# A change to a kernel

A Trainium2 kernel in raw Bass. Each change is traced through the code before it is run; then its result is given, and at the end why.

## The inputs

From the reference program:

~~~python
kernel_name = 'mk_flamingo_gated_d1_seqx_r8_996d9e'
~~~

The reference program's inputs, by name, type and shape:

~~~text
x: float32 [64, 128, 128]
ctx_768: float32 [64, 120, 96]
g_xattn: float32 [1]
g_ffn: float32 [1]
L0_xattn_Wq: float32 [128, 128]
L0_xattn_bq: float32 [128]
L0_xattn_Wk: float32 [96, 128]
L0_xattn_bk: float32 [128]
L0_xattn_Wv: float32 [96, 128]
L0_xattn_bv: float32 [128]
L0_xattn_Wo: float32 [128, 128]
L0_xattn_bo: float32 [128]
L0_ffn_n1_w: float32 [128]
L0_ffn_n2_w: float32 [128]
L0_ffn_wq: float32 [128, 128]
L0_ffn_wk: float32 [128, 128]
L0_ffn_wv: float32 [128, 128]
L0_ffn_wo: float32 [128, 128]
L0_ffn_qn_w: float32 [8]
L0_ffn_kn_w: float32 [8]
L0_ffn_gate_w: float32 [4, 128]
L0_ffn_e0_up: float32 [256, 128]
L0_ffn_e0_down: float32 [128, 256]
L0_ffn_e1_w1: float32 [256, 128]
L0_ffn_e1_w2: float32 [256, 128]
L0_ffn_e1_down: float32 [128, 256]
L0_ffn_e2_l1: float32 [256, 128]
L0_ffn_e2_l2: float32 [256, 256]
L0_ffn_e2_l3: float32 [256, 256]
L0_ffn_e2_l4: float32 [128, 256]
L0_ffn_e3_down: float32 [128, 128]
L0_ffn_e3_up: float32 [256, 128]
L0_ffn_e3_out: float32 [128, 256]
~~~

## The kernel

This version passes the check below. Parts that the changes do not touch are left out, as marked.

~~~python
from contextlib import ExitStack
import numpy as np
import concourse.bass as bass
from concourse import mybir
F32 = mybir.dt.float32
BF16 = mybir.dt.bfloat16
F32R = mybir.dt.float32r
ALU = mybir.AluOpType
ACT = mybir.ActivationFunctionType
AX = mybir.AxisListType
P = 128
SEQS = 64
KV = 120
DC = 96
H = 16
HD = 8
E = 4
HID = 256
KEEP = 32
UP = P - KEEP
G = 4
NG = SEQS // G
TOK = G * P
CT = G * KV
HT = 4
NT = H // HT
HALF = G // 2
VW = HD + 1
SPLIT = 3
HIGH_LOW = {"q": (0, 1, 0), "k": (0, 0, 1)}
LN_EPS = 1e-5
RMS_EPS = 1.1920929e-07
SCALE = float(HD) ** -0.5
MASKED = -1e30
F32_MAX = float(np.finfo(np.float32).max)
WCOLS = [("Wq", P), ("Wk", P), ("Wv", P), ("Wo", P), ("wqk", 2 * P), ("wv", P), ("wo", UP), ("gate", P),
# ... lines 37 to 39 left out
VCOLS = ["bq", "bk", "n1", "n2", "qn", "kn", "gx", "gf"]
ROWS = ["bv", "bo"]
M_FILLS = [("e1_w1", 0), ("e1_w2", 0), ("e1_w1", 1), ("e1_w2", 1), ("e2_l1", 0), ("e2_l1", 1), ("e0_up", 0), ("e0_up", 1),
           ("down", 1), ("e2_l2", 0), ("e2_l2", 1), ("down", 0), ("e3_down", 0), ("e2_l3", 0), ("e2_l3", 1),
           ("e3_up", 0), ("e3_up", 1), ("down", 2), ("down", 3)]
HID_AT = {"e1": 0, "e2_l1": 2, "e0_up": 4, "e2_l2": 0, "e3_down": 4, "e2_l3": 2, "e3_up": 0}
DOWN_OF = {0: "e0_up", 1: "e1", 2: "e2_l3", 3: "e3_up"}
RINGS = {"s1": ["s1a", "s1b"], "s2": ["s2a", "s2b"], "x": ["xa", "xb"], "pv": ["pv"], "t": ["t"]}
BANKS = [b for ring in RINGS.values() for b in ring]
def first_scores():
    tiles = {p: [(p, "s1", (b, c), "s1") for b in range(G) for c in range(NT)] for p in "AB"}
    fills = [("M", "fill", f, "x") for f in M_FILLS]
    between = {
        0: [("M", "squares", 0, None), ("B", "copy", 0, None)],
        1: [("M", "norm", 0, None), ("B", "norm", 0, None)],
        2: [("A", "base", 0, None), ("M", "xfT", 0, "x"), ("B", "hT", 0, "x"), ("A", "v", 0, "x")],
        3: [("M", "logits", 0, "x")],
        4: [("B", "qk", b, "x") for b in range(G)],
        5: [fills.pop(0), fills.pop(0)] + [("B", "squares", 0, None)],
        6: [fills.pop(0), fills.pop(0)] + [("B", "roots", 0, None)],
        7: [("B", "v", 0, "x"), fills.pop(0)],
        8: [("M", "gates", 0, None), fills.pop(0)],
        9: [("B", "scale", 0, None), ("B", "qT", 0, "x"), ("B", "kT", 0, "x")],
    }
    for i in range(10, len(tiles["A"])):
        between[i] = [fills.pop(0)]
    s = []
    for i, tile in enumerate(tiles["A"]):
        s += [tile] + between[i]
    s += [("A", "mT", 0, "x"), fills.pop(0)]
    left = len(fills)
    for i, tile in enumerate(tiles["B"]):
        s.append(tile)
        while fills and len(fills) > left * (len(tiles["B"]) - 3 - i) / (len(tiles["B"]) - 2):
            s.append(fills.pop(0))
    return s + fills + [("M", "store", 0, None), ("B", "mT", 0, "x")]
def second_scores():
    tiles = [(p, b, c) for half in range(G // HALF) for p in "AB" for b in range(half * HALF, (half + 1) * HALF) for c in range(NT)]
    later = {1: [("N", "load", 0, None), ("N", "norm", 0, None)], 6: [("N", "xT", 0, "x")], 9: [("N", "q", 0, "x")],
             11: [("N", "k", 0, "x")]}
    for i, (p, b, c) in enumerate(tiles):
        later.setdefault(i + 2, []).append((p, "pv", (b, c), "pv" if c == NT - 1 else None))
        if c == NT - 1:
            later.setdefault(i + 3, []).append((p, "oT", b, "t"))
            later.setdefault(i + 4, []).append((p, "nT", b, "x"))
            later.setdefault(i + 5, []).append((p, "wo", b, "x"))
            if p == "A" and b == G - 1:
                later.setdefault(i + 6, []).append(("A", "stats", 0, None))
    s = []
    for i in range(len(tiles) + 6):
        if i < len(tiles):
            p, b, c = tiles[i]
            s.append((p, "s2", (b, c), "s2"))
            if (p, b, c) == ("A", G - 1, NT - 1):
                s.append(("N", "stacks", 0, None))
        s += later.get(i, [])
    return s + [("B", "out", 0, None)]
def schedule_of_a_step():
    return first_scores() + second_scores()
SCHEDULE = schedule_of_a_step()
def bank_of_each_use():
    at, out = dict.fromkeys(RINGS, 0), {}
    for part, work, index, ring in SCHEDULE:
        if ring:
            out[part, work, index] = RINGS[ring][at[ring] % len(RINGS[ring])]
            at[ring] += 1
    return out
BANK = bank_of_each_use()
def uses_before(parts, key=None):
    n = dict.fromkeys(BANKS, 0)
    for part, work, index, ring in SCHEDULE:
        if (part, work, index) == key:
            break
        if ring and part in parts:
            n[BANK[part, work, index]] += 1
    return n
PARTS = "NABM"
RAMP = [(-1, "N"), (0, "NA"), (1, "NAB")]
LOOP = (2, NG - 1)
TAIL = [(NG - 1, "ABM"), (NG, "BM"), (NG + 1, "M")]
# ... lines 120 to 123 left out
        self.before = {k: uses_before(parts, k)[BANK[k]] for k in self.works if k in BANK}
        full = uses_before(PARTS)
        self.base = dict.fromkeys(BANKS, 0)
# ... lines 127 to 137 left out
    def group(self, part):
        return self.t + 1 - PARTS.index(part)
    def first(self, part):
        return self.parts != PARTS and self.group(part) == 0
    def fills(self, *key):
        return self.base[BANK[key]] + self.before[key] + 1
    def drains(self, sources, fill=None):
        uses = {}
        for key in sources:
            uses[BANK[key]] = max(uses.get(BANK[key], 0), self.before[key] + 1)
        if fill is not None:
            uses[BANK[fill]] = max(uses.get(BANK[fill], 0), self.before[fill])
        pairs = [(bank, self.base[bank] + n) for bank, n in uses.items()]
        return [(bank, n) for bank, n in pairs if not isinstance(n, int) or n > 0]
def run_steps(engine, step):
    for t, parts in RAMP:
        step(Step(t, parts))
    with engine.Fori(*LOOP) as t:
        step(Step(t, PARTS))
    for t, parts in TAIL:
        step(Step(t, parts))
def build(nc, x, ctxT, weights, vcols, rows, out):
    ctx = ExitStack()
    with ctx:
        def sb(name, shape, dt=F32):
            return ctx.enter_context(nc.sbuf_tensor(name, shape, dt))
        def sem(name):
            return ctx.enter_context(nc.semaphore(name))
        psum = {b: ctx.enter_context(nc.psum_tensor(f"ps_{b}", [P, 512], F32)) for b in BANKS}
        filled = {b: sem(f"filled_{b}") for b in BANKS}
        drained = {b: sem(f"drained_{b}") for b in BANKS}
        W = sb("W", [P, sum(n for _, n in WCOLS)])
        at, w = 0, {}
# ... lines 171 to 183 left out
        identb = sb("identb", [P, P], BF16)
        neg_half = sb("neg_half", [P, G])
        rms_eps = sb("rms_eps", [P, G])
        one = sb("one", [P, 1])
        lower = sb("lower", [P, E * E])
        above = sb("above", [P, 1, P], BF16)
        pick = {"A": sb("pickA", [P, KV], BF16), "B": sb("pickB", [P, P], BF16)}
        xt, xn, x1, xy, x2, ym = (sb(n, [P, G, P]) for n in ("xt", "xn", "x1", "xy", "x2", "ym"))
        hb = xn
        ctT = sb("ctT", [DC, CT])
        xnT, xfT = (sb(n, [P, TOK]) for n in ("xnT", "xfT"))
        hT = xnT
        keys = {"A": KV, "B": P}
        whole = sb("whole", [P, TOK])
        xf = whole[:].rearrange("p (b d) -> p b d", b=G)
        split = {o: sb("split_" + o, [P, 2, TOK], F32R) for o in "qk"}
        scratch = {p + o: nc.dram_tensor(f"scratch_{p}{o}", [P * SPLIT, TOK], F32, kind="Internal").ap() for p in "AB" for o in "qk"}
        qTb = {p: sb("qTb" + p, [P, TOK], BF16) for p in "AB"}
        kTb = {p: sb("kTb" + p, [P, G * keys[p]], BF16) for p in "AB"}
        qd = {p: sb("qd" + p, [P, NT, HT, TOK], F32R) for p in "AB"}
        kst = {p: sb("kst" + p, [P, NT, G * keys[p]], F32R) for p in "AB"}
        kd = {p: sb("kd" + p, [P, H, G * keys[p]], BF16) for p in "AB"}
        mr = {p: sb("mr" + p, [P, H, HALF, P], BF16) for p in "AB"}
        V = {p: sb("V" + p, [P, G, H, VW]) for p in "AB"}
        mpad = {p: sb("mpad" + p, [P, P]) for p in "AB"}
        mneg = {p: mpad[p][:, 0:G * H].rearrange("p (a h b) -> p a h b", a=G // HALF, h=H) for p in "AB"}
        mTb = {p: sb("mTb" + p, [G * H, P], BF16) for p in "AB"}
        qk = sb("qk", [P, G, 2 * P])
        rden = sb("rden", [P, H])
        on = sb("on", [P, P])
        onT = sb("onT", [P, P])
        hid = sb("hid", [P, 6, TOK])
        sq = hid[:, 2:4].rearrange("p a (b d) -> p (a b) d", d=2 * P)
        sqM = hid[:, 2].rearrange("p (b d) -> p b d", b=G)
        probs = hid[:, 0:4]
        th, tu = hid[:, 5], hid[:, 4]
        oT = hid[:, 4]
        stA, stB = sb("stA", [P, G, 6]), sb("stB", [P, G, 6])
        mvA, mvB = sb("mvA", [P, G, 2]), sb("mvB", [P, G, 2])
        veA, veB = sb("veA", [P, G]), sb("veB", [P, G])
        rsA = sb("rsA", [P, G])
        rB = sb("rB", [P, 6, G])
        hs, hr = sb("hs", [P, 2 * H * G]), sb("hr", [P, 2 * H * G])
# ... lines 227 to 230 left out
        gates = sb("gates", [P, G, E])
# ... lines 232 to 236 left out
        stacks_loaded = {p: sem("stacks_loaded" + p) for p in "AB"}
        m_loaded = {p: sem("m_loaded" + p) for p in "AB"}
        cast_ready = {p: sem("cast_ready" + p) for p in "AB"}
        split_ready = {o: sem("split_ready_" + o) for o in "qk"}
        split_stored = {o: sem("split_stored_" + o) for o in "qk"}
        a_stats, a_rstd, xn_ready, x1_base = (sem(n) for n in ("a_stats", "a_rstd", "xn_ready", "x1_base"))
        x1_copied, b_stats, b_pow, b_rs, hb_ready = (sem(n) for n in ("x1_copied", "b_stats", "b_pow", "b_rs", "hb_ready"))
        sq_ready, hs_ready, root_ready, hr_ready, qk_ready = (sem(n) for n in ("sq_ready", "hs_ready", "root_ready", "hr_ready", "qk_ready"))
        y_ready = sem("y_ready")
        m_sq, m_ms, m_r, xf_ready, y_copied = (sem(n) for n in ("m_sq", "m_ms", "m_r", "xf_ready", "y_copied"))
        gate_step, gate_exp, silu_tanh = (sem(n) for n in ("gate_step", "gate_exp", "silu_tanh"))
        rden_ready = sem("rden_ready")
        GROUP_KD, GROUP_STACKS, USE_STORED = 16 * H, 16 * 2 * HT, 16 * SPLIT
        def uses_of_split(st, part):
            g = st.group(part)
            if part == "M":
                return 2 * g + 4 if not isinstance(g, int) else 2 * NG if g == NG - 1 else min(2 * g + 4, 2 * NG - 1)
            if part == "N":
                return 0 if st.first("N") else 2 * g - 1
            return min(2 * g + 2, 2 * NG - 1) if isinstance(g, int) else 2 * g + 2
        SETUP_DVE, SETUP_POOL, SETUP_ACT = 1, 1, 1
        GATE_STEPS = 16
        block = ctx.enter_context(nc.Block())
        @block.sync
        def _(sp):
# ... lines 262 to 264 left out
            def store_split(st, part, to, o):
                n, g = uses_of_split(st, part), st.group(part)
                if not st.first(part):
                    sp.wait_ge(stacks_loaded[to], g * GROUP_STACKS)
                sp.wait_ge(split_ready[o], n * 2 + 2)
                width = G * keys[to] if o == "k" else TOK
                rows3 = scratch[to + o].rearrange("(p s) t -> p s t", s=SPLIT)
                for s in range(SPLIT):
                    sp.dma_start(rows3[:, s, 0:width], split[o][:, HIGH_LOW[o][s], 0:width].bitcast(F32)).then_inc(split_stored[o], 16)
            def load_stacks(st, part, to):
                n = uses_of_split(st, part)
                sp.wait_ge(split_stored["q"], n * USE_STORED + USE_STORED)
                sp.wait_ge(split_stored["k"], n * USE_STORED + USE_STORED)
                rows = HD * SPLIT
                for j in range(HT):
                    at = slice(32 * j, 32 * j + rows)
                    q, k = (scratch[to + o].rearrange("(c j r) t -> j r c t", j=HT, r=rows)[j] for o in "qk")
                    sp.dma_start(qd[to][at, :, j, :].bitcast(F32), q).then_inc(stacks_loaded[to], 16)
                    sp.dma_start(kst[to][at, :, :].bitcast(F32), k[:, :, 0:G * keys[to]]).then_inc(stacks_loaded[to], 16)
            def load_block_diagonal_keys(st, part, to):
                sp.wait_ge(cast_ready[to], st.group(part) * 2 + 2)
                for h in range(H):
                    r = slice(h * HD, h * HD + HD)
                    sp.dma_start(kd[to][r, h, :], kTb[to][r, :]).then_inc(kd_loaded[to], 16)
            def step(st):
                for part, work, index in st.works:
                    g = st.group(part)
                    if (part, work) == ("N", "load"):
                        if not st.first("N"):
                            sp.wait_ge(xn_ready, g)
                            sp.wait_ge(x1_base, g)
                            sp.wait_ge(filled[BANK["A", "v", 0]], st.fills("A", "v", 0))
                        sp.dma_start(xt[:], x[bass.ds(g * G, G), :, :].rearrange("b t d -> t b d")).then_inc(x_loaded, 16)
                        sp.dma_start(ctT[:], ctxT[:, bass.ds(g * CT, CT)]).then_inc(ctx_loaded, 16)
                    elif (part, work) == ("N", "k"):
# ... lines 300 to 311 left out
                        load_stacks(st, "B", "B")
                    elif work == "mT":
                        sp.wait_ge(drained[BANK[part, "mT", 0]], st.fills(part, "mT", 0))
                        sp.dma_start(mr[part][P - 1:P, :, :, :].rearrange("p h b q -> p (h b) q"),
                                     mTb[part][0:H * HALF, :]).then_inc(m_loaded[part], 16)
                    elif work == "s2" and index == (HALF - 1, NT - 1):
                        sp.wait_ge(filled[BANK[part, work, index]], st.fills(part, work, index))
                        sp.dma_start(mr[part][P - 1:P, :, :, :].rearrange("p h b q -> p (h b) q"),
                                     mTb[part][H * HALF:2 * H * HALF, :]).then_inc(m_loaded[part], 16)
            sp.wait_ge(setup_pool, SETUP_POOL)
            sp.wait_ge(setup_dve, SETUP_DVE)
            run_steps(sp, step)
        @block.gpsimd
        def _(pool):
            chain = [0]
            def link(ins):
                chain[0] += 1
                ins.then_inc(setup_pool_chain, 1)
                pool.wait_ge(setup_pool_chain, chain[0])
# ... lines 331 to 334 left out
            link(pool.memset(above[:], 0.0))
            link(pool.affine_select(out=above[:], in_=above[:], compare_op=ALU.is_ge, fill=MASKED, base=0,
                                    pattern=[[0, 1], [-1, P]], channel_multiplier=1))
            link(pool.tensor_copy(pick["B"][:], above[:, 0, :]))
            link(pool.affine_select(out=pick["B"][:], in_=pick["B"][:], compare_op=ALU.is_ge, fill=1.0,
                                    base=P - 2, pattern=[[0, P]], channel_multiplier=-1))
            link(pool.memset(pick["A"][:], 0.0))
            link(pool.affine_select(out=pick["A"][:], in_=pick["A"][:], compare_op=ALU.is_ge, fill=1.0,
                                    base=P - 2, pattern=[[0, KV]], channel_multiplier=-1))
            link(pool.memset(mr["A"][:], 0.0))
            link(pool.memset(mr["B"][:], 0.0))
            link(pool.affine_select(out=mr["B"][:].rearrange("p h b q -> p (h b) q"),
                                    in_=mr["B"][:].rearrange("p h b q -> p (h b) q"), compare_op=ALU.not_equal,
                                    fill=1.0, base=0, pattern=[[0, H * HALF], [-1, P]], channel_multiplier=1))
            link(pool.memset(neg_half[:], -0.5))
            link(pool.memset(rms_eps[:], RMS_EPS))
            link(pool.memset(one[:], 1.0))
# ... lines 352 to 362 left out
            def step(st):
                for part, work, index in st.works:
# ... lines 365 to 368 left out
                    elif (part, work) == ("M", "squares"):
                        pool.wait_ge(y_ready, g + 1)
                        pool.tensor_tensor(sqM, x2[:], x2[:], ALU.mult).then_inc(m_sq, 1)
                        if not st.first("M"):
                            pool.wait_ge(stored, g * 16)
                        pool.tensor_tensor(ym[:], xy[:], ones, ALU.mult).then_inc(y_copied, 1)
                    elif (part, work) == ("M", "norm"):
# ... lines 376 to 394 left out
                        pool.tensor_tensor(rB[:, 5], rB[:, 4], rB[:, 0], ALU.mult).then_inc(b_rs, 1)
                    elif (part, work) == ("A", "base"):
                        if not st.first("A"):
                            pool.wait_ge(hb_ready, g)
                            pool.wait_ge(x1_copied, g)
                        pool.wait_ge(x_loaded, g * 16 + 16)
                        pool.tensor_tensor(x1[:], xt[:], gxbo[:].rearrange("p (a d) -> p a d", a=1).to_broadcast([P, G, P]),
                                           ALU.add).then_inc(x1_base, 1)
                    elif (part, work) == ("B", "squares"):
                        for bank, n in st.drains([("B", "qk", b) for b in range(G)]):
                            pool.wait_ge(drained[bank], n)
                        if not st.first("B"):
                            pool.wait_ge(m_ms, g * 2 - 1)
                        pool.tensor_tensor(sq, qk[:], qk[:], ALU.mult).then_inc(sq_ready, 1)
                    elif (part, work) == ("M", "store"):
                        for bank, n in st.drains([("M", "fill", ("down", e)) for e in range(E)]):
                            pool.wait_ge(drained[bank], n)
# ... lines 412 to 415 left out
        def _(act):
# ... lines 417 to 431 left out
            def step(st):
                for part, work, index in st.works:
# ... lines 434 to 443 left out
                    elif (part, work) == ("M", "xfT"):
                        act.wait_ge(full, st.fills(*key))
                        nc.scalar.activation(xfT[:], bank[:], ACT.Identity, scale=col["n2"]).then_inc(done, 1)
                    elif (part, work) == ("B", "hT"):
                        act.wait_ge(full, st.fills(*key))
                        nc.scalar.activation(hT[:], bank[:], ACT.Identity, scale=col["n1"]).then_inc(done, 1)
                    elif (part, work) == ("B", "qk"):
                        act.wait_ge(full, st.fills(*key))
                        nc.scalar.activation(qk[:, index, :], bank[:, 0:2 * P], ACT.Copy).then_inc(done, 1)
                    elif (part, work) == ("B", "v"):
# ... lines 454 to 465 left out
                        nc.scalar.activation(lg[:, 3], lg[:, 2], ACT.Exp).then_inc(gate_exp, 1)
                    elif work == "mT":
                        act.wait_ge(full, st.fills(*key))
                        nc.scalar.activation(mTb[part][:], bank[0:G * H, 0:P], ACT.Copy).then_inc(done, 1)
                    elif work == "fill" and index[0] == "e1_w1":
                        if index[1]:
                            for b, n in st.drains([("M", "fill", ("e1_w1", index[1] - 1))]):
# ... lines 473 to 493 left out
        def _(dve):
            def statistics(src, stats_of, mv, ve, stats, g):
                for b in range(G):
                    ins = nc.vector.bn_stats(stats_of[:, b, :], src[:, b, :])
                ins.then_inc(stats, 1)
                dve.wait_ge(stats, g * 3 + 1)
                nc.vector.memset(sm[:, 4, 3:4], 0.0)
                for b in range(G):
                    ins = nc.vector.bn_aggr(mv[:, b, :], stats_of[:, b, :])
                ins.then_inc(stats, 1)
                dve.wait_ge(stats, g * 3 + 2)
                nc.vector.tensor_scalar(ve[:], mv[:, :, 1], LN_EPS, None, ALU.add).then_inc(stats, 1)
            def split_rows(st, part, to, o):
                key = (part, {"N": o, "B": o + "T"}[part], 0)
                width = G * keys[to] if o == "k" else TOK
                n = uses_of_split(st, part)
                if not isinstance(n, int) or n > 0:
                    dve.wait_ge(split_stored[o], n * USE_STORED)
                dve.wait_ge(drained[BANK[key]], st.fills(*key))
                nc.vector.tensor_copy(split[o][:, 0, 0:width], whole[:, 0:width]).then_inc(split_ready[o], 1)
                dve.wait_ge(split_ready[o], n * 2 + 1)
                nc.vector.tensor_tensor(split[o][:, 1, 0:width], whole[:, 0:width], split[o][:, 0, 0:width].bitcast(F32),
                                        ALU.subtract).then_inc(split_ready[o], 1)
            def step(st):
                for part, work, index in st.works:
# ... lines 519 to 530 left out
                        for b, n in st.drains([("A", "wo", b) for b in range(G)]):
                            dve.wait_ge(drained[b], n)
                        statistics(x1, stB, mvB, veB, b_stats, g)
                    elif (part, work) == ("B", "norm"):
                        if not st.first("B"):
                            dve.wait_ge(xf_ready, g)
                        dve.wait_ge(b_rs, g + 1)
                        for b in range(G):
                            nc.vector.tensor_scalar(x2[:, b, :], x1[:, b, :], mvB[:, b, 0:1], rB[:, 0, b:b + 1],
                                                    ALU.subtract, ALU.mult)
                            ins = nc.vector.tensor_scalar(hb[:, b, :], x1[:, b, :], mvB[:, b, 0:1], rB[:, 5, b:b + 1],
                                                          ALU.subtract, ALU.mult)
                        ins.then_inc(hb_ready, 1)
                    elif (part, work) == ("M", "squares"):
                        dve.wait_ge(m_sq, g + 1)
                        nc.vector.tensor_reduce(ssM[:], sqM, AX.X, ALU.add).then_inc(m_ms, 1)
                        dve.wait_ge(m_ms, g * 2 + 1)
                        nc.vector.tensor_scalar(msM[:], ssM[:], 1.0 / P, RMS_EPS, ALU.mult, ALU.add).then_inc(m_ms, 1)
                    elif (part, work) == ("M", "norm"):
                        dve.wait_ge(split_ready["k"], uses_of_split(st, "M") * 2)
                        dve.wait_ge(m_r, g + 1)
                        for b in range(G):
                            ins = nc.vector.tensor_scalar(xf[:, b, :], x2[:, b, :], rM[:, b:b + 1], None, ALU.mult)
# ... lines 554 to 562 left out
                                V["A"][0:KV, b, :, 0:HD], bank[0:KV, b * P:(b + 1) * P].rearrange("p (h d) -> p h d", h=H),
                                bv[0:KV, :].rearrange("p (h d) -> p h d", h=H), ALU.add)
                        ins.then_inc(done, 1)
                    elif (part, work) == ("B", "roots"):
                        dve.wait_ge(sq_ready, g + 1)
                        nc.vector.tensor_reduce(hs[:], sq.rearrange("p b (h d) -> p (b h) d", d=HD), AX.X, ALU.add)\
                            .then_inc(hs_ready, 1)
                        dve.wait_ge(hs_ready, g * 2 + 1)
                        nc.vector.tensor_scalar(hs[:], hs[:], 1.0 / HD, RMS_EPS, ALU.mult, ALU.add).then_inc(hs_ready, 1)
# ... lines 572 to 586 left out
                    elif work == "s1":
                        b, c = index
                        k = keys[part]
                        dve.wait_ge(full, st.fills(*key))
                        nc.vector.tensor_reduce(mneg[part][:, b // HALF, c * HT:(c + 1) * HT, b % HALF],
                                                bank[:, 0:HT * k].rearrange("p (h k) -> p h k", h=HT),
                                                AX.X, ALU.max, negate=True).then_inc(done, 1)
                    elif work == "fill" and index[0] == "e1_w2":
# ... lines 595 to 621 left out
                    elif work == "oT":
                        dve.wait_ge(full, st.fills(*key))
                        v = bank[:].rearrange("p (h e) -> p h e", h=H)
                        nc.vector.reciprocal(rden[:].rearrange("p (h a) -> p h a", a=1), v[:, :, HD:VW]).then_inc(rden_ready, 1)
                        dve.wait_ge(rden_ready, st.fills(*key))
                        nc.vector.tensor_tensor(on[:].rearrange("p (h d) -> p h d", h=H), v[:, :, 0:HD],
                                                rden[:].rearrange("p (h a) -> p h a", a=1).to_broadcast([P, H, HD]),
                                                ALU.mult).then_inc(done, 1)
# ... lines 630 to 648 left out
                def link(ins):
                    ins.then_inc(gate_step, 1)
                    n[0] += 1
                    dve.wait_ge(gate_step, g * GATE_STEPS + n[0])
                def over_experts(a):
                    return a.rearrange("p (b a) -> p b a", a=1).to_broadcast([P, G, E])
# ... lines 655 to 681 left out
                assert n[0] == GATE_STEPS
            for p in "AB":
                nc.vector.memset(qd[p][:].bitcast(F32), 0.0)
                nc.vector.memset(kst[p][:].bitcast(F32), 0.0)
                nc.vector.memset(kd[p][:], 0.0)
                nc.vector.memset(mpad[p][:], 0.0)
            nc.vector.memset(psum["pv"][:], 0.0)
# ... lines 689 to 696 left out
        def _(pe):
            pe.wait_ge(setup_dve, SETUP_DVE)
            mm = nc.tensor.matmul
            def transposes(st, key, of, n, sources=()):
                for b, v in st.drains(sources, key):
                    pe.wait_ge(drained[b], v)
                for b in range(n):
                    ins = nc.tensor.transpose(psum[BANK[key]][:, b * P:(b + 1) * P], of(b), identf[:])
                ins.then_inc(filled[BANK[key]], 1)
            def step(st):
                for part, work, index in st.works:
# ... lines 708 to 735 left out
                        for b in range(G):
                            ins = mm(bank[:, b * P:(b + 1) * P], xfT[:, b * P:(b + 1) * P], w["gate"], start=True, stop=True)
                        ins.then_inc(done, 1)
                    elif (part, work) == ("B", "hT"):
                        pe.wait_ge(hb_ready, g + 1)
                        transposes(st, key, lambda b: hb[:, b, :], G)
                    elif (part, work) == ("B", "qk"):
                        for b, v in st.drains([("B", "hT", 0)], key):
                            pe.wait_ge(drained[b], v)
                        mm(bank[:, 0:2 * P], hT[:, index * P:(index + 1) * P], w["wqk"], start=True, stop=True).then_inc(done, 1)
                    elif (part, work) == ("B", "v"):
# ... lines 747 to 773 left out
                    elif work == "s2":
                        b, c = index
                        k = keys[part]
                        if index == (0, 0):
                            pe.wait_ge(stacks_loaded[part], g * GROUP_STACKS + GROUP_STACKS)
                        if b % HALF == 0 and c == 0:
                            pe.wait_ge(m_loaded[part], g * 32 + 16 * (b // HALF) + 16)
                        for bk, v in st.drains([], key):
                            pe.wait_ge(drained[bk], v)
                        o = bank[0:k, :].rearrange("p (h q) -> p h q", h=HT)
                        mm(o, kst[part][:, c, b * k:(b + 1) * k], qd[part][:, c, :, b * P:(b + 1) * P], start=True, stop=False)
                        mm(o, pick[part][:], mr[part][:, c * HT:(c + 1) * HT, b % HALF, :], start=False, stop=True)\
                            .then_inc(done, 1)
                    elif work == "pv":
                        b, c = index
                        k = keys[part]
# ... lines 790 to 833 left out
def kernel(**inputs):
# ... lines 835 to 840 left out
    def wide(m):
        out = _np.zeros((P, m.shape[1]), m.dtype)
        out[:m.shape[0]] = m
        return out
    def chunks(m):
        return _np.concatenate([m[:P], m[P:]], axis=1)
# ... lines 847 to 853 left out
    cols = {"bq": a["bq"], "bk": a["bk"], "n1": f["n1_w"], "n2": f["n2_w"], "qn": _np.tile(f["qn_w"], H),
            "kn": _np.tile(f["kn_w"], H), "gx": _np.repeat(i["g_xattn"], P), "gf": _np.repeat(i["g_ffn"], P)}
# ... lines 856 to 863 left out
    args = [nc.dram_tensor(f"in_{n}", v.shape, mybir.dt.from_np(v.dtype), kind="ExternalInput").ap() for n, v in arrays.items()]
    o = nc.dram_tensor("out_x", (SEQS, P, P), F32, kind="ExternalOutput").ap()
# ... lines 866 to 869 left out
~~~

## The check

Each version is built for the chip and then run in the instruction-level simulator with its race detector on. The run must end, and the outputs must be finite and agree with the reference within bounds. A version can fail by a data race, a semaphore race, a deadlock, NaN or inf, wrong values, a read of memory that it has not written, or a refusal by the build. The simulator fills memory that was never written with NaN and refuses most reads of bytes that still belong to an earlier tile.

## Change 1, to the kernel above

~~~diff
--- before.py
+++ after.py
@@ -24,7 +24,6 @@
 CT = G * KV
 HT = 4
 NT = H // HT
-HALF = G // 2
 VW = HD + 1
 SPLIT = 3
 HIGH_LOW = {"q": (0, 1, 0), "k": (0, 0, 1)}
@@ -44,54 +43,62 @@
            ("e3_up", 0), ("e3_up", 1), ("down", 2), ("down", 3)]
 HID_AT = {"e1": 0, "e2_l1": 2, "e0_up": 4, "e2_l2": 0, "e3_down": 4, "e2_l3": 2, "e3_up": 0}
 DOWN_OF = {0: "e0_up", 1: "e1", 2: "e2_l3", 3: "e3_up"}
-RINGS = {"s1": ["s1a", "s1b"], "s2": ["s2a", "s2b"], "x": ["xa", "xb"], "pv": ["pv"], "t": ["t"]}
-BANKS = [b for ring in RINGS.values() for b in ring]
+RINGS = {"s1": ["s1a", "s1b"], "s2": ["s2a", "s2b"], "x": ["xa", "xb"],
+         "pvA": ["pv"], "pvB": ["pv", "s1a"], "tA": ["t"], "tB": ["t", "s1b"]}
+BANKS = ["s1a", "s1b", "s2a", "s2b", "xa", "xb", "pv", "t"]
+S1B_EARLY = 6
 def first_scores():
-    tiles = {p: [(p, "s1", (b, c), "s1") for b in range(G) for c in range(NT)] for p in "AB"}
+    a, b = ([(p, "s1", (b, c), "s1") for b in range(G) for c in range(NT)] for p in "AB")
     fills = [("M", "fill", f, "x") for f in M_FILLS]
     between = {
-        0: [("M", "squares", 0, None), ("B", "copy", 0, None)],
-        1: [("M", "norm", 0, None), ("B", "norm", 0, None)],
-        2: [("A", "base", 0, None), ("M", "xfT", 0, "x"), ("B", "hT", 0, "x"), ("A", "v", 0, "x")],
-        3: [("M", "logits", 0, "x")],
-        4: [("B", "qk", b, "x") for b in range(G)],
-        5: [fills.pop(0), fills.pop(0)] + [("B", "squares", 0, None)],
-        6: [fills.pop(0), fills.pop(0)] + [("B", "roots", 0, None)],
-        7: [("B", "v", 0, "x"), fills.pop(0)],
-        8: [("M", "gates", 0, None), fills.pop(0)],
-        9: [("B", "scale", 0, None), ("B", "qT", 0, "x"), ("B", "kT", 0, "x")],
+        0: [("M", "squares", 0, None), ("B", "roots", 0, None)],
+        1: [("B", "v", 0, "x"), ("M", "norm", 0, None)],
+        2: [("B", "scale", 0, None), ("A", "v", 0, "x")],
+        3: [("M", "copy", 0, None), ("B", "copy", 0, None), ("B", "qT", 0, "x"), ("B", "kT", 0, "x")],
+        4: [("M", "xfT", 0, "x"), ("B", "norm", 0, None)],
+        5: [("M", "logits", 0, "x"), fills.pop(0), ("A", "base", 0, None)],
+        6: [fills.pop(0)],
+        7: [fills.pop(0)],
+        8: [fills.pop(0), ("M", "gates", 0, None)],
     }
-    for i in range(10, len(tiles["A"])):
+    for i in range(9, len(a)):
         between[i] = [fills.pop(0)]
     s = []
-    for i, tile in enumerate(tiles["A"]):
+    for i, tile in enumerate(a):
         s += [tile] + between[i]
-    s += [("A", "mT", 0, "x"), fills.pop(0)]
-    left = len(fills)
-    for i, tile in enumerate(tiles["B"]):
-        s.append(tile)
-        while fills and len(fills) > left * (len(tiles["B"]) - 3 - i) / (len(tiles["B"]) - 2):
-            s.append(fills.pop(0))
-    return s + fills + [("M", "store", 0, None), ("B", "mT", 0, "x")]
+    s += [("A", "mT", 0, "x")]
+    for i, fill in enumerate(fills):
+        s += [fill] + (b[i + S1B_EARLY - len(fills):i + S1B_EARLY - len(fills) + 1] if i >= len(fills) - S1B_EARLY else [])
+    return s + [("M", "store", 0, None)]
 def second_scores():
-    tiles = [(p, b, c) for half in range(G // HALF) for p in "AB" for b in range(half * HALF, (half + 1) * HALF) for c in range(NT)]
-    later = {1: [("N", "load", 0, None), ("N", "norm", 0, None)], 6: [("N", "xT", 0, "x")], 9: [("N", "q", 0, "x")],
-             11: [("N", "k", 0, "x")]}
+    tiles = [(p, b, c) for p in "AB" for b in range(G) for c in range(NT)]
+    left = [("B", "s1", (b, c), "s1") for b in range(G) for c in range(NT)][S1B_EARLY:]
+    later = {i: [tile] for i, tile in enumerate(left)}
+    later[len(left)] = [("B", "mT", 0, "x")]
+    later[2].append(("N", "load", 0, None))
+    later[3].append(("N", "norm", 0, None))
+    later[12] = [("N", "xT", 0, "x")]
+    later[14] = [("N", "q", 0, "x")]
+    later[16] = [("N", "k", 0, "x")]
+    later[17] = [("N", "stacks", 0, None)]
     for i, (p, b, c) in enumerate(tiles):
-        later.setdefault(i + 2, []).append((p, "pv", (b, c), "pv" if c == NT - 1 else None))
+        later.setdefault(i + 2, []).append((p, "pv", (b, c), "pv" + p if c == NT - 1 else None))
         if c == NT - 1:
-            later.setdefault(i + 3, []).append((p, "oT", b, "t"))
-            later.setdefault(i + 4, []).append((p, "nT", b, "x"))
-            later.setdefault(i + 5, []).append((p, "wo", b, "x"))
-            if p == "A" and b == G - 1:
-                later.setdefault(i + 6, []).append(("A", "stats", 0, None))
+            later.setdefault(i + 4, []).append((p, "oT", b, "t" + p))
+            later.setdefault(i + 5, []).append((p, "nT", b, "x"))
+            later.setdefault(i + 6, []).append((p, "wo", b, "x"))
+    n = G * NT + 5
+    later[n + 1].append(("A", "stats", 0, None))
+    later[n + 4].append(("A", "norm", 0, None))
+    later[n + 6].append(("A", "hT", 0, "x"))
+    for b in range(G):
+        later[n + 7 + b].append(("A", "qk", b, "x"))
+    later[n + 10].append(("A", "squares", 0, None))
     s = []
     for i in range(len(tiles) + 6):
         if i < len(tiles):
             p, b, c = tiles[i]
             s.append((p, "s2", (b, c), "s2"))
-            if (p, b, c) == ("A", G - 1, NT - 1):
-                s.append(("N", "stacks", 0, None))
         s += later.get(i, [])
     return s + [("B", "out", 0, None)]
 def schedule_of_a_step():
@@ -187,12 +194,11 @@
         one = sb("one", [P, 1])
         lower = sb("lower", [P, E * E])
         above = sb("above", [P, 1, P], BF16)
-        pick = {"A": sb("pickA", [P, KV], BF16), "B": sb("pickB", [P, P], BF16)}
         xt, xn, x1, xy, x2, ym = (sb(n, [P, G, P]) for n in ("xt", "xn", "x1", "xy", "x2", "ym"))
-        hb = xn
+        hb = sb("hb", [P, G, P])
         ctT = sb("ctT", [DC, CT])
         xnT, xfT = (sb(n, [P, TOK]) for n in ("xnT", "xfT"))
-        hT = xnT
+        hT = sb("hT", [P, TOK])
         keys = {"A": KV, "B": P}
         whole = sb("whole", [P, TOK])
         xf = whole[:].rearrange("p (b d) -> p b d", b=G)
@@ -200,20 +206,19 @@
         scratch = {p + o: nc.dram_tensor(f"scratch_{p}{o}", [P * SPLIT, TOK], F32, kind="Internal").ap() for p in "AB" for o in "qk"}
         qTb = {p: sb("qTb" + p, [P, TOK], BF16) for p in "AB"}
         kTb = {p: sb("kTb" + p, [P, G * keys[p]], BF16) for p in "AB"}
-        qd = {p: sb("qd" + p, [P, NT, HT, TOK], F32R) for p in "AB"}
+        qd = {p: sb("qd" + p, [P, HT, NT, TOK], F32R) for p in "AB"}
         kst = {p: sb("kst" + p, [P, NT, G * keys[p]], F32R) for p in "AB"}
         kd = {p: sb("kd" + p, [P, H, G * keys[p]], BF16) for p in "AB"}
-        mr = {p: sb("mr" + p, [P, H, HALF, P], BF16) for p in "AB"}
         V = {p: sb("V" + p, [P, G, H, VW]) for p in "AB"}
         mpad = {p: sb("mpad" + p, [P, P]) for p in "AB"}
-        mneg = {p: mpad[p][:, 0:G * H].rearrange("p (a h b) -> p a h b", a=G // HALF, h=H) for p in "AB"}
-        mTb = {p: sb("mTb" + p, [G * H, P], BF16) for p in "AB"}
+        mneg = {p: mpad[p][:, 0:G * H].rearrange("p (j c b) -> p j c b", j=HT, c=NT) for p in "AB"}
+        mTr = {p: sb("mT" + p, [G * H, P], F32R) for p in "AB"}
         qk = sb("qk", [P, G, 2 * P])
         rden = sb("rden", [P, H])
         on = sb("on", [P, P])
         onT = sb("onT", [P, P])
         hid = sb("hid", [P, 6, TOK])
-        sq = hid[:, 2:4].rearrange("p a (b d) -> p (a b) d", d=2 * P)
+        sq = sb("sq", [P, G, 2 * P])
         sqM = hid[:, 2].rearrange("p (b d) -> p b d", b=G)
         probs = hid[:, 0:4]
         th, tu = hid[:, 5], hid[:, 4]
@@ -241,12 +246,12 @@
         split_stored = {o: sem("split_stored_" + o) for o in "qk"}
         a_stats, a_rstd, xn_ready, x1_base = (sem(n) for n in ("a_stats", "a_rstd", "xn_ready", "x1_base"))
         x1_copied, b_stats, b_pow, b_rs, hb_ready = (sem(n) for n in ("x1_copied", "b_stats", "b_pow", "b_rs", "hb_ready"))
-        sq_ready, hs_ready, root_ready, hr_ready, qk_ready = (sem(n) for n in ("sq_ready", "hs_ready", "root_ready", "hr_ready", "qk_ready"))
+        x2_ready, sq_ready, hs_ready, root_ready, hr_ready, qk_ready = (sem(n) for n in ("x2_ready", "sq_ready", "hs_ready", "root_ready", "hr_ready", "qk_ready"))
         y_ready = sem("y_ready")
         m_sq, m_ms, m_r, xf_ready, y_copied = (sem(n) for n in ("m_sq", "m_ms", "m_r", "xf_ready", "y_copied"))
         gate_step, gate_exp, silu_tanh = (sem(n) for n in ("gate_step", "gate_exp", "silu_tanh"))
         rden_ready = sem("rden_ready")
-        GROUP_KD, GROUP_STACKS, USE_STORED = 16 * H, 16 * 2 * HT, 16 * SPLIT
+        GROUP_KD, GROUP_STACKS, GROUP_M, USE_STORED = 16 * H, 16 * 2 * HT, 16 * HT, 16 * SPLIT
         def uses_of_split(st, part):
             g = st.group(part)
             if part == "M":
@@ -279,7 +284,7 @@
                 for j in range(HT):
                     at = slice(32 * j, 32 * j + rows)
                     q, k = (scratch[to + o].rearrange("(c j r) t -> j r c t", j=HT, r=rows)[j] for o in "qk")
-                    sp.dma_start(qd[to][at, :, j, :].bitcast(F32), q).then_inc(stacks_loaded[to], 16)
+                    sp.dma_start(qd[to][at, j, :, :].bitcast(F32), q).then_inc(stacks_loaded[to], 16)
                     sp.dma_start(kst[to][at, :, :].bitcast(F32), k[:, :, 0:G * keys[to]]).then_inc(stacks_loaded[to], 16)
             def load_block_diagonal_keys(st, part, to):
                 sp.wait_ge(cast_ready[to], st.group(part) * 2 + 2)
@@ -312,12 +317,10 @@
                         load_stacks(st, "B", "B")
                     elif work == "mT":
                         sp.wait_ge(drained[BANK[part, "mT", 0]], st.fills(part, "mT", 0))
-                        sp.dma_start(mr[part][P - 1:P, :, :, :].rearrange("p h b q -> p (h b) q"),
-                                     mTb[part][0:H * HALF, :]).then_inc(m_loaded[part], 16)
-                    elif work == "s2" and index == (HALF - 1, NT - 1):
-                        sp.wait_ge(filled[BANK[part, work, index]], st.fills(part, work, index))
-                        sp.dma_start(mr[part][P - 1:P, :, :, :].rearrange("p h b q -> p (h b) q"),
-                                     mTb[part][H * HALF:2 * H * HALF, :]).then_inc(m_loaded[part], 16)
+                        for j in range(HT):
+                            row = 32 * j + HD * SPLIT
+                            sp.dma_start(qd[part][row:row + 1, j, :, :].rearrange("p c (b q) -> p (c b) q", b=G).bitcast(F32),
+                                         mTr[part][j * NT * G:(j + 1) * NT * G, :].bitcast(F32)).then_inc(m_loaded[part], 16)
             sp.wait_ge(setup_pool, SETUP_POOL)
             sp.wait_ge(setup_dve, SETUP_DVE)
             run_steps(sp, step)
@@ -335,17 +338,6 @@
             link(pool.memset(above[:], 0.0))
             link(pool.affine_select(out=above[:], in_=above[:], compare_op=ALU.is_ge, fill=MASKED, base=0,
                                     pattern=[[0, 1], [-1, P]], channel_multiplier=1))
-            link(pool.tensor_copy(pick["B"][:], above[:, 0, :]))
-            link(pool.affine_select(out=pick["B"][:], in_=pick["B"][:], compare_op=ALU.is_ge, fill=1.0,
-                                    base=P - 2, pattern=[[0, P]], channel_multiplier=-1))
-            link(pool.memset(pick["A"][:], 0.0))
-            link(pool.affine_select(out=pick["A"][:], in_=pick["A"][:], compare_op=ALU.is_ge, fill=1.0,
-                                    base=P - 2, pattern=[[0, KV]], channel_multiplier=-1))
-            link(pool.memset(mr["A"][:], 0.0))
-            link(pool.memset(mr["B"][:], 0.0))
-            link(pool.affine_select(out=mr["B"][:].rearrange("p h b q -> p (h b) q"),
-                                    in_=mr["B"][:].rearrange("p h b q -> p (h b) q"), compare_op=ALU.not_equal,
-                                    fill=1.0, base=0, pattern=[[0, H * HALF], [-1, P]], channel_multiplier=1))
             link(pool.memset(neg_half[:], -0.5))
             link(pool.memset(rms_eps[:], RMS_EPS))
             link(pool.memset(one[:], 1.0))
@@ -369,6 +361,7 @@
                     elif (part, work) == ("M", "squares"):
                         pool.wait_ge(y_ready, g + 1)
                         pool.tensor_tensor(sqM, x2[:], x2[:], ALU.mult).then_inc(m_sq, 1)
+                    elif (part, work) == ("M", "copy"):
                         if not st.first("M"):
                             pool.wait_ge(stored, g * 16)
                         pool.tensor_tensor(ym[:], xy[:], ones, ALU.mult).then_inc(y_copied, 1)
@@ -395,17 +388,15 @@
                         pool.tensor_tensor(rB[:, 5], rB[:, 4], rB[:, 0], ALU.mult).then_inc(b_rs, 1)
                     elif (part, work) == ("A", "base"):
                         if not st.first("A"):
-                            pool.wait_ge(hb_ready, g)
+                            pool.wait_ge(x2_ready, g)
                             pool.wait_ge(x1_copied, g)
                         pool.wait_ge(x_loaded, g * 16 + 16)
                         pool.tensor_tensor(x1[:], xt[:], gxbo[:].rearrange("p (a d) -> p a d", a=1).to_broadcast([P, G, P]),
                                            ALU.add).then_inc(x1_base, 1)
-                    elif (part, work) == ("B", "squares"):
-                        for bank, n in st.drains([("B", "qk", b) for b in range(G)]):
+                    elif (part, work) == ("A", "squares"):
+                        for bank, n in st.drains([("A", "qk", b) for b in range(G)]):
                             pool.wait_ge(drained[bank], n)
-                        if not st.first("B"):
-                            pool.wait_ge(m_ms, g * 2 - 1)
-                        pool.tensor_tensor(sq, qk[:], qk[:], ALU.mult).then_inc(sq_ready, 1)
+                        pool.tensor_tensor(sq[:], qk[:], qk[:], ALU.mult).then_inc(sq_ready, 1)
                     elif (part, work) == ("M", "store"):
                         for bank, n in st.drains([("M", "fill", ("down", e)) for e in range(E)]):
                             pool.wait_ge(drained[bank], n)
@@ -444,10 +435,10 @@
                     elif (part, work) == ("M", "xfT"):
                         act.wait_ge(full, st.fills(*key))
                         nc.scalar.activation(xfT[:], bank[:], ACT.Identity, scale=col["n2"]).then_inc(done, 1)
-                    elif (part, work) == ("B", "hT"):
+                    elif (part, work) == ("A", "hT"):
                         act.wait_ge(full, st.fills(*key))
                         nc.scalar.activation(hT[:], bank[:], ACT.Identity, scale=col["n1"]).then_inc(done, 1)
-                    elif (part, work) == ("B", "qk"):
+                    elif (part, work) == ("A", "qk"):
                         act.wait_ge(full, st.fills(*key))
                         nc.scalar.activation(qk[:, index, :], bank[:, 0:2 * P], ACT.Copy).then_inc(done, 1)
                     elif (part, work) == ("B", "v"):
@@ -466,7 +457,7 @@
                         nc.scalar.activation(lg[:, 3], lg[:, 2], ACT.Exp).then_inc(gate_exp, 1)
                     elif work == "mT":
                         act.wait_ge(full, st.fills(*key))
-                        nc.scalar.activation(mTb[part][:], bank[0:G * H, 0:P], ACT.Copy).then_inc(done, 1)
+                        nc.scalar.activation(mTr[part][:], bank[0:G * H, 0:P], ACT.Copy).then_inc(done, 1)
                     elif work == "fill" and index[0] == "e1_w1":
                         if index[1]:
                             for b, n in st.drains([("M", "fill", ("e1_w1", index[1] - 1))]):
@@ -531,16 +522,19 @@
                         for b, n in st.drains([("A", "wo", b) for b in range(G)]):
                             dve.wait_ge(drained[b], n)
                         statistics(x1, stB, mvB, veB, b_stats, g)
+                    elif (part, work) == ("A", "norm"):
+                        dve.wait_ge(b_rs, g + 1)
+                        for b in range(G):
+                            ins = nc.vector.tensor_scalar(hb[:, b, :], x1[:, b, :], mvB[:, b, 0:1], rB[:, 5, b:b + 1],
+                                                          ALU.subtract, ALU.mult)
+                        ins.then_inc(hb_ready, 1)
                     elif (part, work) == ("B", "norm"):
                         if not st.first("B"):
                             dve.wait_ge(xf_ready, g)
-                        dve.wait_ge(b_rs, g + 1)
-                        for b in range(G):
-                            nc.vector.tensor_scalar(x2[:, b, :], x1[:, b, :], mvB[:, b, 0:1], rB[:, 0, b:b + 1],
-                                                    ALU.subtract, ALU.mult)
-                            ins = nc.vector.tensor_scalar(hb[:, b, :], x1[:, b, :], mvB[:, b, 0:1], rB[:, 5, b:b + 1],
+                        for b in range(G):
+                            ins = nc.vector.tensor_scalar(x2[:, b, :], x1[:, b, :], mvB[:, b, 0:1], rB[:, 0, b:b + 1],
                                                           ALU.subtract, ALU.mult)
-                        ins.then_inc(hb_ready, 1)
+                        ins.then_inc(x2_ready, 1)
                     elif (part, work) == ("M", "squares"):
                         dve.wait_ge(m_sq, g + 1)
                         nc.vector.tensor_reduce(ssM[:], sqM, AX.X, ALU.add).then_inc(m_ms, 1)
@@ -563,9 +557,9 @@
                                 V["A"][0:KV, b, :, 0:HD], bank[0:KV, b * P:(b + 1) * P].rearrange("p (h d) -> p h d", h=H),
                                 bv[0:KV, :].rearrange("p (h d) -> p h d", h=H), ALU.add)
                         ins.then_inc(done, 1)
-                    elif (part, work) == ("B", "roots"):
+                    elif (part, work) == ("A", "squares"):
                         dve.wait_ge(sq_ready, g + 1)
-                        nc.vector.tensor_reduce(hs[:], sq.rearrange("p b (h d) -> p (b h) d", d=HD), AX.X, ALU.add)\
+                        nc.vector.tensor_reduce(hs[:], sq[:].rearrange("p b (h d) -> p (b h) d", d=HD), AX.X, ALU.add)\
                             .then_inc(hs_ready, 1)
                         dve.wait_ge(hs_ready, g * 2 + 1)
                         nc.vector.tensor_scalar(hs[:], hs[:], 1.0 / HD, RMS_EPS, ALU.mult, ALU.add).then_inc(hs_ready, 1)
@@ -588,7 +582,7 @@
                         b, c = index
                         k = keys[part]
                         dve.wait_ge(full, st.fills(*key))
-                        nc.vector.tensor_reduce(mneg[part][:, b // HALF, c * HT:(c + 1) * HT, b % HALF],
+                        nc.vector.tensor_reduce(mneg[part][:, :, c, b],
                                                 bank[:, 0:HT * k].rearrange("p (h k) -> p h k", h=HT),
                                                 AX.X, ALU.max, negate=True).then_inc(done, 1)
                     elif work == "fill" and index[0] == "e1_w2":
@@ -682,7 +676,7 @@
                 assert n[0] == GATE_STEPS
             for p in "AB":
                 nc.vector.memset(qd[p][:].bitcast(F32), 0.0)
-                nc.vector.memset(kst[p][:].bitcast(F32), 0.0)
+                nc.vector.memset(kst[p][:].bitcast(F32), 1.0)
                 nc.vector.memset(kd[p][:], 0.0)
                 nc.vector.memset(mpad[p][:], 0.0)
             nc.vector.memset(psum["pv"][:], 0.0)
@@ -736,11 +730,11 @@
                         for b in range(G):
                             ins = mm(bank[:, b * P:(b + 1) * P], xfT[:, b * P:(b + 1) * P], w["gate"], start=True, stop=True)
                         ins.then_inc(done, 1)
-                    elif (part, work) == ("B", "hT"):
+                    elif (part, work) == ("A", "hT"):
                         pe.wait_ge(hb_ready, g + 1)
                         transposes(st, key, lambda b: hb[:, b, :], G)
-                    elif (part, work) == ("B", "qk"):
-                        for b, v in st.drains([("B", "hT", 0)], key):
+                    elif (part, work) == ("A", "qk"):
+                        for b, v in st.drains([("A", "hT", 0)], key):
                             pe.wait_ge(drained[b], v)
                         mm(bank[:, 0:2 * P], hT[:, index * P:(index + 1) * P], w["wqk"], start=True, stop=True).then_inc(done, 1)
                     elif (part, work) == ("B", "v"):
@@ -776,14 +770,16 @@
                         k = keys[part]
                         if index == (0, 0):
                             pe.wait_ge(stacks_loaded[part], g * GROUP_STACKS + GROUP_STACKS)
-                        if b % HALF == 0 and c == 0:
-                            pe.wait_ge(m_loaded[part], g * 32 + 16 * (b // HALF) + 16)
+                            pe.wait_ge(m_loaded[part], g * GROUP_M + GROUP_M)
                         for bk, v in st.drains([], key):
                             pe.wait_ge(drained[bk], v)
                         o = bank[0:k, :].rearrange("p (h q) -> p h q", h=HT)
-                        mm(o, kst[part][:, c, b * k:(b + 1) * k], qd[part][:, c, :, b * P:(b + 1) * P], start=True, stop=False)
-                        mm(o, pick[part][:], mr[part][:, c * HT:(c + 1) * HT, b % HALF, :], start=False, stop=True)\
-                            .then_inc(done, 1)
+                        ins = mm(o, kst[part][:, c, b * k:(b + 1) * k], qd[part][:, :, c, b * P:(b + 1) * P],
+                                 start=True, stop=part == "A")
+                        if part == "B":
+                            ins = mm(o, above[:, 0, :], identb[:].rearrange("p (a q) -> p a q", a=1).to_broadcast([P, HT, P]),
+                                     start=False, stop=True)
+                        ins.then_inc(done, 1)
                     elif work == "pv":
                         b, c = index
                         k = keys[part]
~~~

### Trace

**Step 1. The hunks in order.**
- `HALF` goes. `RINGS` gets `pvA`, `pvB`, `tA`, `tB`; `BANKS` becomes an explicit list of eight. `pvB` alternates `pv`/`s1a`, and `tB` alternates `t`/`s1b`.
- `first_scores` and `second_scores` are rewritten: 6 B `s1` tiles run early and 10 run among the `s2` tiles. `hT`, `qk`, `squares` and a new `norm` become part A. `oT` moves from i+3 to i+4.
- `hb`, `hT` and `sq` get their own buffers. `pick` and `mr` go. `qd` is laid out [P, HT, NT, TOK]. `mTr` is F32R [64,128], and `mneg` is viewed as (j c b).
- `x2_ready` and `GROUP_M` = 64 are added. Sync issues four m DMAs into rows 32j+24 of `qd`.
- Pool: setup entries go, `("M","copy")` is separated, `base` waits on `x2_ready`, and squares moves to A.
- ACT: `hT` and `qk` become A, and `mT` writes `mTr`.
- DVE: A `norm` writes `hb`, B `norm` writes `x2`, the `hs` reduction moves to A, the `s1` output is re-indexed, and `kst` is memset to 1.0.
- PE: A's `s2` becomes one matmul; B's gets a second one with `above` and `identb`.

**Step 2. The ring and bank arithmetic.** `BANK` is computed over one full step. A has 4·4 = 16 `s1` tiles, so 8 fall on `s1a` and 8 on `s1b`. B's 16 split the same way. `("A","oT",b)` takes `t` four times. `("B","oT",b)` takes `t`, `s1b`, `t`, `s1b`. `("B","pv",(b,3))` takes `pv`, `s1a`, `pv`, `s1a`. The eight banks still fill the 8 banks of 2 KiB.

**Step 3. The folded maximum.** Does the row meet the right heads? `mneg[part][:, :, c, b]` takes four heads j, matching HT values from the reduce. After the transpose, row j·16 + c·4 + b holds (j,c,b). The DMA takes rows j·16 to j·16+15 into `qd` row 32j+24, block j, in order (c b). The stacks fill rows 32j..32j+23, since `rows` = 24. `kst` row 32j+24 keeps the memset value 1.0, and the `qd` rows 25 to 31 of each strip stay 0. Block j therefore gets its own maximum added exactly once; the indices agree.

**Step 4. Reuse of `qd` and `mTr`.** Could the m DMA for group g overwrite the row while `s2` of g−1 reads it? The DMA waits on `drained` of `mT`, ACT waits on `filled`, and PE issues that transpose after the preceding group's `s2` matmuls. The Trainium skill's tensor engine page states that matmuls complete in program order. ACT's next write of `mTr` is behind a later transpose, itself behind `pe.wait_ge(m_loaded[part], g * GROUP_M + GROUP_M)`: 64, 128 and so on, equal to four DMAs of 16. That closes the reuse.

**Step 5. The changed B buffers.** Does `base` overwrite `x1` before `x2` is made? Pool waits `x2_ready >= g`; B `norm` increments it once per B group, so A group g waits for B group g−1. `x2` itself is guarded by `xf_ready >= g`. `hb` is read by PE only after `hb_ready >= g + 1`. The separate `hT` and `sq` remove sharing. The complete left-out `roots` and `scale` bodies cannot be traced.

**Step 6. Stale rows in `s1a` used for pv.** Only `psum["pv"]` is memset. B `s1` tiles write 4·128 = 512 columns over 128 query rows of `s1a` before `("B","pv",(1,3))`, so that bank has been written. The pv matmul body is left out, so no more is claimed about its rows.

**Step 7. Counters that relied on one bank per kind of work.** The DVE `oT` code is untouched (hunks at −588 and −682 carry the same offset of −6):
`nc.vector.reciprocal(...).then_inc(rden_ready, 1)`
`dve.wait_ge(rden_ready, st.fills(*key))`
`fills` returns `self.base[BANK[key]] + self.before[key] + 1`, the number of fills of a bank. `rden_ready` counts reciprocals. In the old code `t` was used by `oT` only, so the two numbers agreed. Do they still agree?

First trips:
- Step t = 0, parts "NA": A `oT` b = 0..3 on `t` has fills 1, 2, 3, 4. `rden_ready` after each reciprocal is 1, 2, 3, 4. Each wait passes.
- Step t = 1, parts "NAB": base of `t` is 4. A gives 5 to 8 against 5 to 8. B b = 0 on `t` gives 4+4+1 = 9 against 9, which passes.
- B b = 1 on `s1b`: base is 8 (A's `s1` tiles of step 0). Before it in this step come 8 A tiles and 8 B tiles. Fills is 8+16+1 = 25. `rden_ready` is 10 after this reciprocal.

The wait for 25 sits on DVE itself, and the only printed increment is on DVE's own reciprocal, whose next execution comes later in the same queue. The semaphore stays at 10.

**Step 8. Can anything else supply the missing 15?** `rden_ready` appears in its declaration and in these two lines; its name and purpose give no other incrementer, though some engine lines are left out. The wait before it, `dve.wait_ge(full, st.fills(*key))`, uses `filled["s1b"]` and legitimately reaches 25 with PE's transposes, so DVE does arrive here. The loop and tail are never entered by DVE. PE then stops at `nT`, which needs `on`.

**Step 9. Remaining places.** The DMA and matmul shapes agree: `qd[:, :, c, b*P:...]` is [128, 4, 128], and `identb` broadcast is [128, 4, 128] bf16 beside bf16 `above`. Pool's `link` counts its own chain, so removed setup entries shift nothing. A single F32R matmul with `stop=part == "A"` closes its group for A. `m_ms` and `b_rs` keep one group's increments per step. No printed line gives an earlier certain fault.

**Step 10. Weighing.** The stall of step 7 needs no particular timing: DVE asks for 25 where 10 is the most it can reach, in the ramp step t = 1, on every schedule. A race in a re-ordered buffer is only possible, on lines partly left out. The forecast is that the run stops, with DVE waiting for ever on `rden_ready` in the second B `oT`.

Verdict before the run: it deadlocks (chance of passing: 3 in 100).

### Result

The version deadlocked.

~~~text
DeadlockException: Deadlock detected!
simulate(): machine quiescent with 27 timeline(s) still parked — deadlock:
  core 0 I-1848: parked on SemWait { wait: SyncWait { sync_type: semaphore, id: 160, ant_name: Some("rden_ready"), wait_mode: sem_ge_imm, wait_value: Some(25), wait_reg: None }, receive_overhead_ns: 7 }
  core 0 I-242: parked on SemWait { wait: SyncWait { sync_type: semaphore, id: 131, ant_name: Some("cast_readyB"), wait_mode: sem_ge_reg, wait_value: None, wait_reg: Some("SP_tmp_239") }, receive_overhead_ns: 0 }
  core 0 I-3512: parked on SemWait { wait: SyncWait { sync_type: semaphore, id: 109, ant_name: Some("drained_s1b"), wait_mode: sem_ge_imm, wait_value: Some(25), wait_reg: None }, receive_overhead_ns: 12 }
  core 0 I-552: parked on SemWait { wait: SyncWait { sync_type: semaphore, id: 112, ant_name: Some("drained_xa"), wait_mode: sem_ge_imm, wait_value: Some(23), wait_reg: None }, receive_overhead_ns: 8 }
[cut]
~~~

## Trying a fix

Step 7 found this: `rden_ready` parked at 25, B `oT` on `s1b`; the message is cut. Repair must count reciprocals, so each part gets its own semaphore. Reordering also likely lets B `qT` overwrite `xf` in `whole` before M `xfT` reads it; `xf` gets its own buffer.

~~~diff
--- before.py
+++ after.py
@@ -202,5 +202,5 @@
         keys = {"A": KV, "B": P}
         whole = sb("whole", [P, TOK])
-        xf = whole[:].rearrange("p (b d) -> p b d", b=G)
+        xf = sb("xf", [P, TOK])[:].rearrange("p (b d) -> p b d", b=G)
         split = {o: sb("split_" + o, [P, 2, TOK], F32R) for o in "qk"}
         scratch = {p + o: nc.dram_tensor(f"scratch_{p}{o}", [P * SPLIT, TOK], F32, kind="Internal").ap() for p in "AB" for o in "qk"}
@@ -251,5 +251,5 @@
         m_sq, m_ms, m_r, xf_ready, y_copied = (sem(n) for n in ("m_sq", "m_ms", "m_r", "xf_ready", "y_copied"))
         gate_step, gate_exp, silu_tanh = (sem(n) for n in ("gate_step", "gate_exp", "silu_tanh"))
-        rden_ready = sem("rden_ready")
+        rden_ready = {p: sem("rden_ready" + p) for p in "AB"}
         GROUP_KD, GROUP_STACKS, GROUP_M, USE_STORED = 16 * H, 16 * 2 * HT, 16 * HT, 16 * SPLIT
         def uses_of_split(st, part):
@@ -617,6 +617,6 @@
                         dve.wait_ge(full, st.fills(*key))
                         v = bank[:].rearrange("p (h e) -> p h e", h=H)
-                        nc.vector.reciprocal(rden[:].rearrange("p (h a) -> p h a", a=1), v[:, :, HD:VW]).then_inc(rden_ready, 1)
-                        dve.wait_ge(rden_ready, st.fills(*key))
+                        nc.vector.reciprocal(rden[:].rearrange("p (h a) -> p h a", a=1), v[:, :, HD:VW]).then_inc(rden_ready[part], 1)
+                        dve.wait_ge(rden_ready[part], g * G + index + 1)
                         nc.vector.tensor_tensor(on[:].rearrange("p (h d) -> p h d", h=H), v[:, :, 0:HD],
                                                 rden[:].rearrange("p (h a) -> p h a", a=1).to_broadcast([P, H, HD]),
~~~

Each part's groups run in order with four reciprocals each, so `g * G + index + 1` is exact in ramp, loop and tail. The separate `xf` keeps M's rows until PE reads them; its 2 KiB a partition is less than the removed `mr` freed. One semaphore is added. The deadlock hid every later step, including all M work, so another ordering fault on left-out lines is the main risk; a pass is still more likely. Chance of passing: 72 in 100.

The patched version passed the check.

The run confirms that the per-part count removes the stall and that the steps after it pass; it was not on a chip. It does not prove that the `xf` hunk was needed: that hunk rests on left-out lines, and no run tested it alone. That buffer gives up 2 KiB a partition, and M `norm` keeps its wait on `split_ready["k"]`, written for the shared `whole`: a place to re-examine.

## Why change 1 failed

A semaphore wait must ask for a number of the events that raise it. `fills` counts every fill of a bank, `rden_ready` only reciprocals; the code's arithmetic gives the rule. Before the change `oT` alone used `t`, so both counts rose together. A chip would be harmed too: the Trainium skill's page on hangs lists unsatisfiable semaphore waits as a cause.

The trace in hindsight. The forecast was right. Step 7 decided it; its numbers recount correctly. Step 8 inferred that no left-out line increments `rden_ready`, and step 7 took the untouched `oT` lines from offsets; the message settles both for this run. Step 5 left `roots` and `scale` open, and step 6 the pv matmul; the patched version has since run them through to compared outputs.

One place went unexamined in the trace: `xf` was a view of `whole`, and `xfT` now follows B's `qT` and `kT`, whose results `split_rows` reads from `whole`. M first works at t = 2, after the stop. The patched version gave `xf` its own buffer at once, so no run shows what the shared one would have done.

To carry over. When a change lets one kind of work share a PSUM bank with another, or spreads it over several banks, check every wait whose target is computed from one bank's fill count but whose semaphore counts other events. Check the uses of the old bank as well as those of the new one: a target that is too high stops the run when the missing increments can come only from behind the wait, or not at all, and one that is too low lets a reader pass early.
